# A change to a kernel

A Trainium2 kernel in Tile for eight cores. Each change is traced through the code before it is run; then its result is given, and at the end why.

## The inputs

From the reference program:

~~~python
kernel_name = 'mk_xattn_ffn_d1_seqx_r4_db638b'
~~~

The reference program's inputs, by name, type and shape, before any split over the cores:

~~~text
x: bfloat16 [16, 256, 256]
ctx_1024: bfloat16 [16, 256, 256]
L0_xattn_igate_kernel: bfloat16 [768, 8]
L0_xattn_igate_bias: bfloat16 [8]
L0_xattn_fgate_kernel: bfloat16 [768, 8]
L0_xattn_fgate_bias: bfloat16 [8]
L0_xattn_outnorm_weight: bfloat16 [8, 32]
L0_ffn_w12: bfloat16 [8, 1024, 256]
L0_ffn_w3: bfloat16 [8, 256, 512]
L0_ffn_gate_w: bfloat16 [8, 256]
~~~

## The kernel

This version passes the check below. Parts that the changes do not touch are left out, as marked.

~~~python
import math
from contextlib import ExitStack
import concourse.bass as bass
import concourse.tile as tile
from concourse import mybir
from concourse.libnrt import PhysicalAddress, get_dma_mask_from_physical, logical_to_physical_core_id
BF = mybir.dt.bfloat16
F32 = mybir.dt.float32
U32 = mybir.dt.uint32
I32 = mybir.dt.int32
ALU = mybir.AluOpType
ACT = mybir.ActivationFunctionType
AX = mybir.AxisListType
ENG = mybir.EngineType
GROUPS = [list(range(8))]
MESH = ("core_a", "core_b", "hbm")
C = 64
def input_shard_spec():
    return {
        "x": (MESH, None, None),
        "ctx_1024": (MESH, None, None),
        "L0_ffn_w12": (MESH, None, None),
        "L0_ffn_w3": (MESH, None, None),
    }
WEIGHT = {
# ... lines 26 to 266 left out
class Plan:
    LAT = {"P": 0.2, "A": 0.13, "D": 0.13, "G": 0.15}
    def __init__(self, banks, free):
        self.banks = {k: [0.0] * n for k, n in banks.items()}
        self.free = dict(free)
        self.ops, self.tiles, self.hints, self.boost = {}, {}, [], {}
    def op(self, name, eng, fn, deps=(), acq=(), uses=(), at=0.0, tail=0.0, every=False):
        assert name not in self.ops, name
        for tag, tile in acq:
            self.tiles[tile] = dict(tag=tag, users=set())
            uses = (*uses, tile)
        self.ops[name] = dict(eng=eng, fn=fn, deps=list(deps), acq=acq, uses=uses, at=at, tail=tail, every=every)
    def run(self):
        ops = self.ops
        for n, o in ops.items():
            for u in o["uses"]:
                self.tiles[u]["users"].add(n)
        succ = {n: [] for n in ops}
        for n, o in ops.items():
            for d in o["deps"]:
                succ[d].append(n)
        for a, b in self.hints:
            succ[a].append(b)
        memo = {}
        def path(n):
            if n not in memo:
                memo[n] = ops[n]["tail"] + min(ops[n]["eng"].values()) + 0.13 + max((path(m) for m in succ[n]), default=0.0)
            return memo[n]
        for n in ops:
            path(n)
        for n in ops:
            memo[n] += self.boost.get(n, 0.0)
        end, eng_of, todo = {}, {}, list(ops)
        while todo:
            cand = []
            for n in todo:
                o = ops[n]
                if any(d not in end for d in o["deps"]):
                    continue
                t = o["at"]
                t = max([t] + [min(self.banks[tag]) for tag, _ in o["acq"]])
                if t == math.inf:
                    continue
                best = None
                if o["every"]:
                    st = max([t, max(self.free.values()) - 1.0] + [end[d] for d in o["deps"]])
                    best = (st, "D", min(o["eng"].values()))
                for e, dur in () if o["every"] else o["eng"].items():
                    last = [end_ + 0.15 for u in o["uses"] for e_, end_ in self.tiles[u].get("last", {}).items() if e_ != e]
                    st = max([t, *last, self.free[e]] + [end[d] + (self.LAT[eng_of[d]] if eng_of[d] != e else 0.1 * (e != "P")) for d in o["deps"]])
                    if best is None or st + dur < best[0] + best[2]:
                        best = (st, e, dur)
                cand.append((best, n))
            assert cand, todo
            t0 = min(c[0][0] for c in cand)
            (st, e, dur), n = max((c for c in cand if c[0][0] <= t0 + 0.1), key=lambda c: memo[c[1]])
            for (s2, e2, d2), m in cand:
                if e2 == e and memo[m] > memo[n] and s2 < st + 0.5 * dur:
                    (st, e, dur), n = (s2, e2, d2), m
            o = ops[n]
            for tag, tile in o["acq"]:
                slots = self.banks[tag]
                k = slots.index(min(slots))
                slots[k] = math.inf
                self.tiles[tile]["slot"] = k
            if e == "P":
                self.idle(st - self.free[e])
            o["fn"](e, 0.0)
            self.free[e] = end[n] = st + dur
            if o["every"]:
                for k in self.free:
                    self.free[k] = max(self.free[k] + dur, st)
            eng_of[n] = e
            todo.remove(n)
            for u in o["uses"]:
                x = self.tiles[u]
                x["users"].discard(n)
                x.setdefault("last", {})[e] = st + dur
                x["end"] = max(x.get("end", 0.0), st + dur)
                if not x["users"]:
                    self.banks[x["tag"]][x["slot"]] = x["end"] + 0.1
def kernel(tc, ins, outs):
    nc = tc.nc
    V, S, G, T = nc.vector, nc.scalar, nc.gpsimd, nc.tensor
    out = outs[0]
    x, ctx = ins["x"], ins["ctx_1024"]
    pre = "L0_xattn_"
    HL = 0.5 * math.log(32.0)
    with (
        tc.sbuf_pool(name="const", bufs=1) as cp,
        tc.sbuf_pool(name="work", bufs=2) as wp,
        tc.psum_pool(name="psA", bufs=2) as psA,
        tc.psum_pool(name="psB", bufs=2) as psB,
        tc.psum_pool(name="psH", bufs=1) as psH,
        tc.psum_pool(name="psM", bufs=1) as psM,
        ExitStack() as stack,
    ):
        x_sb = cp.tile([128, 4, 256], BF, name="x_sb")
        c_sb = cp.tile([128, 4, 256], BF, name="c_sb")
        wraw = cp.tile([128, 2, 6, 8], BF, name="wraw")
        w12_sb = cp.tile([128, 8, 256], BF, name="w12_sb")
        w3_sb = cp.tile([128, 2, 512], BF, name="w3_sb")
        braw = cp.tile([48, 1], BF, name="braw")
        ow_sb = cp.tile([128, 256], BF, name="ow_sb")
        gw_sb = cp.tile([8, 256], BF, name="gw_sb")
        xv = x[:, :, :].rearrange("b (s p) d -> p b s d", p=128)
        for b in range(2):
            nc.sync.dma_start(out=x_sb[:, 2 * b : 2 * b + 2], in_=xv[:, b])
        nc.scalar.dma_start(out=c_sb[:], in_=ctx[:, :, :].rearrange("b (s p) d -> p (b s) d", p=128))
        nc.sync.dma_start(out=wraw[:, 0], in_=ins[pre + "fgate_kernel"][:, :].rearrange("(k p) n -> p k n", p=128))
        nc.sync.dma_start(out=wraw[:, 1], in_=ins[pre + "igate_kernel"][:, :].rearrange("(k p) n -> p k n", p=128))
        nc.sync.dma_start(out=w12_sb[:], in_=ins["L0_ffn_w12"][0, :, :].rearrange("(j p) d -> p j d", p=128))
        nc.sync.dma_start(out=w3_sb[:], in_=ins["L0_ffn_w3"][0, :, :].rearrange("(j p) d -> p j d", p=128))
        stack.enter_context(tc.manual_schedule(engines={ENG.DVE, ENG.PE, ENG.Activation, ENG.Pool}))
        S.preload_act_table_set("natural_log_exp_and_others")
        G.memset(braw[:], 0.0)
        for b in range(2):
            for r0, nm in ((0, "fgate_bias"), (32, "igate_bias")):
                nc.sync.dma_start(
                    out=braw[r0 + 8 * b : r0 + 8 * b + 8, 0:1], in_=ins[pre + nm][:].rearrange("(n o) -> n o", o=1)
                )
        nc.sync.dma_start(out=gw_sb[:], in_=ins["L0_ffn_gate_w"][:, :])
        nc.sync.dma_start(
            out=ow_sb[:], in_=ins[pre + "outnorm_weight"][:, :].rearrange("h d -> (h d)").partition_broadcast(128)
        )
        dif = cp.tile([128, 128], F32, name="dif")
        iotaC = cp.tile([128, C], BF, name="iotaC")
        iota8 = cp.tile([128, 2, 8], F32, name="iota8")
        d16 = cp.tile([128, 16], F32, name="d16")
        ident = cp.tile([128, 128], BF, name="ident")
        identf = cp.tile([128, 128], F32, name="identf")
        neg = cp.tile([128, 4, 128], BF, name="neg")
        tri = cp.tile([128, 128], BF, name="tri")
        cen = cp.tile([128, 128], BF, name="cen")
        bm = cp.tile([128, 4], F32, name="bm")
        zero = cp.tile([128, 1], F32, name="zero")
        ones = cp.tile([128, 1], BF, name="ones")
        most = cp.tile([1, 2], I32, name="most")
        over = cp.tile([1, 1], I32, name="over")
        sel16 = cp.tile([128, 16], F32, name="sel16")
        sel = cp.tile([128, 16, 128], BF, name="sel")
        m2 = cp.tile([128, 256], BF, name="m2")
        wz = cp.tile([128, 2, 6, 48], BF, name="wz")
        bias = cp.tile([48, 1], F32, name="bias")
        v1 = cp.tile([128, 4, 8, 33], BF, name="v1")
        cTm = [cp.tile([128, 4, 2, 256], BF, name=f"cTm{b}") for b in range(2)]
        sb_ = [cp.tile([128, 2, 4, 33], BF, name=f"sb{b}") for b in range(2)]
        st6 = cp.tile([128, 4, 6], F32, name="st6")
        mv = cp.tile([128, 4, 2], F32, name="mv")
        lnv = cp.tile([128, 4], F32, name="lnv")
        rs = cp.tile([128, 4], F32, name="rs")
        q_sb = cp.tile([128, 4, 256], BF, name="q_sb")
        cT = [cp.tile([128, 2, 256], BF, name=f"cT{b}") for b in range(2)]
        qT = [cp.tile([128, 2, 256], BF, name=f"qT{b}") for b in range(2)]
        wT = [cp.tile([128, 1024], BF, name=f"wT{k}") for k in range(3)]
        wall = [cp.tile([128, 8, 1024], BF, name=f"wall{k}") for k in range(3)]
        af = cp.tile([16, 256], F32, name="af")
        mf = cp.tile([16, 256], F32, name="mf")
        ef = cp.tile([16, 256], F32, name="ef")
        lf = cp.tile([16, 256], F32, name="lf")
        cs = cp.tile([16, 256], F32, name="cs")
        av = cp.tile([16, 256], F32, name="av")
        mm = cp.tile([16, 256], F32, name="mm")
        rr = cp.tile([16, 4, 128], F32, name="rr")
        ig = cp.tile([16, 128], F32, name="ig")
        aT = cp.tile([128, 2, 16], F32, name="aT")
        wf = cp.tile([128, 4, 16], F32, name="wf")
        gsum = cp.tile([8, 1], F32, name="gsum")
        gwc = cp.tile([8, 256], F32, name="gwc")
        gwT = cp.tile([128, 2, 8], F32, name="gwT")
        o_sb = [cp.tile([128, 2, 256], BF, name=f"o_sb{b}") for b in range(2)]
        oall = [cp.tile([128, 8, 512], BF, name=f"oall{b}") for b in range(2)]
        cc = stack.enter_context(
            tc.collective(replica_groups=GROUPS, shared_outs=[w[:] for w in wall] + [o[:] for o in oall], sems=5)
        )
        def send_weights(k):
            inc = cc.remote_dma_broadcast_einops(wall[k][:], wT[k][:], remote_sem=cc.sems[k], repeat="R p f -> S p R f")
            cc.wait_inc(cc.sems[k], inc, acquire=[wall[k][:]])
        def transp(ps, src, b):
            for dt in range(2):
                for st in range(2):
                    T.transpose(ps[:, dt, 128 * st : 128 * st + 128], src[:, 2 * b + st, 128 * dt : 128 * dt + 128], ident[:])
        def masked_keys(t):
            for b in range(2):
                for k in range(4):
                    rows, cols = slice(32 * k, 32 * k + 32), slice(128 * t, 128 * t + 128)
                    G.tensor_copy(cTm[b][rows, k, :, cols], cT[b][rows, :, cols])
        wm = psM.tile([128, 512], F32, name="rt")[:, 0:128]
        def warm(n):
            for _ in range(int(n)):
                T.matmul(wm, ident[:], ident[:], start=True, stop=True, skip_group_check=True)
        G.iota(dif[:], [[1, 128]], base=0, channel_multiplier=-1, allow_small_or_imprecise_dtypes=True)
        G.iota(d16[:], [[1, 16]], base=0, channel_multiplier=-1, allow_small_or_imprecise_dtypes=True)
        G.memset(zero[:], 0.0)
        G.memset(ones[:], 1.0)
        G.memset(wz[:], 0.0)
        G.memset(cen[:], 0.0)
        G.memset(bm[:], 0.0)
        for k in range(4):
            G.memset(cen[32 * k : 32 * k + 32, 32 * k : 32 * k + 32], -1.0 / 32.0)
            G.memset(bm[32 * k : 32 * k + 32, k : k + 1], 1.0)
        G.memset(v1[:, :, :, 32:33], 1.0)
        for b in range(2):
            for g in range(2):
                c0 = 32 * g + 8 * b
                G.tensor_copy(wz[:, b, :, c0 : c0 + 8], wraw[:, g])
        G.memset(m2[:], 0.0)
        G.memset(cTm[0][:], 0.0)
        G.memset(cTm[1][:], 0.0)
        V.tensor_scalar(ident[:], dif[:], 0.0, None, ALU.is_equal)
        warm(24)
        V.tensor_scalar(sel16[:], d16[:], 0.0, None, ALU.is_equal)
        V.scalar_tensor_tensor(sel16[:], d16[:], -32.0, sel16[:], ALU.is_equal, ALU.add)
        V.tensor_scalar(identf[:], dif[:], 0.0, None, ALU.is_equal)
        V.tensor_scalar(tri[:], dif[:], 0.0, None, ALU.is_gt)
        for i in range(4):
            V.bn_stats(st6[:, i], x_sb[:, i])
        for i in range(4):
            V.bn_aggr(mv[:, i], st6[:, i])
        S.mul(sel[:], sel16[:].unsqueeze(2).to_broadcast([128, 16, 128]), -1.0)
        S.activation(lnv[:], mv[:, :, 1], ACT.Ln, bias=1e-5)
        S.activation(rs[:], lnv[:], ACT.Exp, scale=-0.5)
        V.tensor_tensor(cen[:], cen[:], ident[:], ALU.add)
        pc = [psA.tile([128, 2, 256], BF, name="pm") for _ in range(2)]
        for b in range(2):
            transp(pc[b], c_sb, b)
        for b in range(2):
            S.copy(cT[b][:], pc[b][:])
        warm(12)
        for i in range(4):
            V.tensor_scalar(q_sb[:, i], x_sb[:, i], mv[:, i, 0:1], rs[:, i : i + 1], ALU.subtract, ALU.mult)
        gp = psM.tile([48, 256], F32, name="yp")
        pq_ = [psB.tile([128, 2, 256], BF, name="pq") for _ in range(2)]
        for b in range(2):
            transp(pq_[b], q_sb, b)
            for k in range(2, 6):
                T.matmul(gp[:], wz[:, b, k], cT[b][:, k % 2], start=(b == 0 and k == 2), stop=False)
        n = 8
        H0 = psH.tile([128, 512], F32, name="H0")
        vp = [H0[:].rearrange("p (i c) -> p i c", i=2), psH.tile([128, 2, 256], F32, name="H1")[:]]
        S.copy(qT[0][:], pq_[0][:])
        V.tensor_copy(qT[1][:], pq_[1][:])
        pw = [psA.tile([128, 1024], BF, name="pm") for _ in range(2)]
        for j in range(8):
            T.transpose(pw[0][:, 128 * j : 128 * j + 128], w12_sb[:, j, 0:128], ident[:])
        for b in range(2):
            for k in range(2):
                T.matmul(gp[:], wz[:, b, k], qT[b][:, k], start=False, stop=(n == 11))
                n += 1
        for j in range(8):
            T.transpose(pw[1][:, 128 * j : 128 * j + 128], w12_sb[:, j, 128:256], ident[:])
        halves = [slice(0, 128), slice(128, 256)]
        V.tensor_copy(bias[:], braw[:])
        V.tensor_reduce(gsum[:], gw_sb[:], AX.X, ALU.add)
        V.scalar_tensor_tensor(gwc[:], gsum[:].to_broadcast([8, 256]), -1.0 / 256.0, gw_sb[:], ALU.mult, ALU.add)
        V.tensor_copy(wT[0][:], pw[0][:])
        V.tensor_scalar(mf[:], gp[0:16], bias[0:16], 0.0, ALU.add, ALU.min)
        V.tensor_scalar(neg[:], dif[:].unsqueeze(1).to_broadcast([128, 4, 128]), 0.0, -1e30, ALU.is_lt, ALU.mult)
        for c in halves:
            S.activation(af[:, c], gp[0:16, c], ACT.Abs, bias=bias[0:16])
            S.activation(ef[:, c], af[:, c], ACT.Exp, scale=-1.0)
            S.activation(lf[:, c], ef[:, c], ACT.Ln, bias=1.0)
        S.activation(ig[:], gp[32:48, 128:256], ACT.Identity, bias=bias[32:48])
        for i in range(4):
            for dt in range(2):
                T.matmul(
                    vp[i // 2][:, i % 2, 128 * dt : 128 * dt + 128],
                    cT[i // 2][:, dt, 128 * (i % 2) : 128 * (i % 2) + 128],
                    cen[:], start=True, stop=True,
                )
        pw2 = psM.tile([128, 1024], BF, name="rt")
        for ht in range(4):
            for j in range(2):
                T.transpose(pw2[:, 256 * ht + 128 * j : 256 * ht + 128 * j + 128], w3_sb[:, j, 128 * ht : 128 * ht + 128], ident[:])
        wm = psA.tile([128, 512], F32, name="pm")[:, 0:128]
        warm(14)
        masked_keys(0)
        send_weights(0)
        masked_keys(1)
        def forget(c):
            first = cs[:, 127:128] if c.start else 0.0
            V.tensor_tensor_scan(cs[:, c], mf[:, c], lf[:, c], first, ALU.add, ALU.subtract)
            if c.start:
                V.tensor_tensor(av[:, c], ig[:], cs[:, c], ALU.subtract)
            else:
                V.scalar_tensor_tensor(av[:, c], gp[32:48, c], bias[32:48], cs[:, c], ALU.add, ALU.subtract)
        def largest(c):
            V.tensor_tensor_scan(mm[:, c], av[:, c], av[:, c], mm[:, 127:128] if c.start else -3.0e38, ALU.max, ALU.max)
        def m2_rows(c):
            V.tensor_copy(m2[0:16, c], mm[:, c])
            V.tensor_tensor(m2[32:48, c], mm[:, c], m2[0:16, c], ALU.subtract)
        forget(halves[0])
        largest(halves[0])
        m2_rows(halves[0])
        for j in range(2):
            S.copy(v1[:, 2 * j : 2 * j + 2, :, 0:32], vp[j].rearrange("p i (h d) -> p i h d", h=8))
        S.copy(wT[1][:], pw[1][:])
        S.copy(wT[2][:], pw2[:])
        send_weights(1)
        send_weights(2)
        for b in range(2):
            G.memset(sb_[b][:], 0.0)
        G.iota(iotaC[:], [[1, C]], base=-256, channel_multiplier=0, allow_small_or_imprecise_dtypes=True)
        G.iota(iota8[:, 0], [[1, 8]], base=0, channel_multiplier=0, allow_small_or_imprecise_dtypes=True)
        G.iota(
            iota8[:, 1].rearrange("p (a j) -> p a j", j=2), [[2, 4], [-1, 2]], base=1, channel_multiplier=0,
            allow_small_or_imprecise_dtypes=True,
        )
        tps = psM.tile([128, 128], F32, name="yp")
        gps = tps[:, 96:112].rearrange("p (a e) -> p a e", a=2)
        tps = tps[:, 0:96].rearrange("p (a e) -> p a e", a=6)
        for dt in range(2):
            T.transpose(gps[:, dt], gwc[:, 128 * dt : 128 * dt + 128], identf[0:8, 0:8])
        T.transpose(tps[:, 0], av[:, 0:128], identf[0:16, 0:16])
        warm(13)
        V.tensor_scalar(aT[:, 0], tps[:, 0], -HL, None, ALU.add)
        V.tensor_copy(gwT[:], gps)
        forget(halves[1])
        largest(halves[1])
        m2_rows(halves[1])
        x1 = cp.tile([128, 4, 256], F32, name="x1")
        xln = cp.tile([128, 4, 256], BF, name="xln")
        names = set()
        def sb(name, shape, dt=F32):
            return cp.tile(shape, dt, name=name)
        def tt(e, *args):
            {"D": V, "G": G}[e].tensor_tensor(*args)
        def copy(e, o_, i_):
            V.tensor_copy(o_, i_) if e == "D" else S.copy(o_, i_)
        plan = Plan(
            banks={"pm": 2, "pq": 2, "H0": 1, "H1": 1, "rt": 1, "yp": 1, "hid": 4, "sl": 4},
            free={"P": 12.64, "A": 13.1, "D": 14.15, "G": 14.1},
        )
        op = plan.op
        ps = {}
        pools = {"pm": psA, "pq": psB, "H0": psH, "H1": psH, "rt": psM, "yp": psM}
        def opens(tag, key, shape, dt=F32):
            if tag == "H0":
                ps[key] = H0[:, 0:264].rearrange("p (h d) -> p h d", h=8) if len(shape) == 3 and shape[1] == 8 else H0[:].rearrange("p (i c) -> p i c", i=2)
                return ps[key]
            ps[key] = pools[tag].tile(shape, dt, name=tag)
            return ps[key]
        def idle(t):
            tag = next((k for k in ("yp", "rt") if plan.banks[k][0] <= plan.free["P"]), None)
            if t > 0.14 and tag and "0.h03" not in ps:
                w = psM.tile([128, 512], F32, name=tag)
                for _ in range(max(1, int(0.8 * t / 0.0667))):
                    T.matmul(w[:, 0:128], ident[:], ident[:], start=True, stop=True, skip_group_check=True)
        plan.idle = idle
        ps["tps"] = tps
        M0 = mm[:, 127:128]
        plan.tiles["tps"] = dict(tag="yp", users=set(), slot=0)
        plan.banks["yp"][0] = math.inf
        def rr_(e, idle):
            V.tensor_scalar(rr[:, 0], av[:, 0:128], M0, HL, ALU.subtract, ALU.subtract)
            V.tensor_scalar(rr[:, 1], mm[:, 128:256], -1.0, M0, ALU.mult, ALU.add)
            V.scalar_tensor_tensor(rr[:, 2:4].rearrange("p a c -> p (a c)"), mm[:], -1.0, cs[:], ALU.mult, ALU.subtract)
        def rrT(e, idle):
            for st in range(4):
                T.transpose(tps[:, 2 + st], rr[:, st], identf[0:16, 0:16])
        op("avT", {"P": 0.05}, lambda e, i: T.transpose(tps[:, 1], av[:, 128:256], identf[0:16, 0:16]), uses=["tps"], at=13.8)
        op("aT1", {"D": 0.08}, lambda e, i: V.tensor_scalar(aT[:, 1], tps[:, 1], -HL, None, ALU.add), ["avT"], uses=["tps"])
        op("rr", {"D": 0.74}, rr_)
        op("rrT", {"P": 0.15}, rrT, ["rr"], uses=["tps"])
        op("wf", {"A": 0.1}, lambda e, i: S.activation(wf[:], tps[:, 2:6], ACT.Exp), ["rrT"], uses=["tps"])
        op("wfm", {"D": 0.09}, lambda e, i: V.tensor_scalar(wf[:, 2:4], wf[:, 2:4], 4e12, None, ALU.min), ["wf"])
        def attention(z):
            q = f"{z}."
            sl = slice(128 * z, 128 * z + 128)
            D = [sb(f"{q}D{g}", [128, 4, 128], BF) for g in range(4)]
            Cm = [sb(f"{q}Cm{g}", [128, 4, 128], BF) for g in range(4)]
            def state(u):
                w = f"{q}{u}"
                hd = slice(8 * u, 8 * u + 8)
                v1s = sb(w + "v1s", [128, 8, 33], BF)
                hs = sb(w + "hs", [128, 8, 33], BF)
                op(
                    w + "st1", {"D": 0.34, "G": 0.6},
                    lambda e, i: tt(e, v1s[:], v1[:, 2 * u], wf[:, 0, hd].unsqueeze(2).to_broadcast([128, 8, 33]), ALU.mult), ["wf"],
                )
                def sp(e, idle):
                    t = opens("yp", w + "sp", [128, 2, 4, 33])
                    for dt in range(2):
                        T.matmul(t[:, dt], c_sb[:, 2 * u, 128 * dt : 128 * dt + 128], v1s[:, 4 * dt : 4 * dt + 4], start=True, stop=True)
                op(w + "sp", {"P": 0.14}, sp, [w + "st1"], acq=[("yp", w + "sp")])
                def sbm(e, idle):
                    if e == "D":
                        V.tensor_tensor(
                            sb_[u][:], ps[w + "sp"][:], bm[:].unsqueeze(1).unsqueeze(3).to_broadcast([128, 2, 4, 33]), ALU.mult
                        )
                        return
                    for k in range(4):
                        S.copy(sb_[u][32 * k : 32 * k + 32, :, k], ps[w + "sp"][32 * k : 32 * k + 32, :, k])
                op(w + "sbm", {"D": 0.34, "A": 0.44}, sbm, [w + "sp"], uses=[w + "sp"])
                def hp(e, idle):
                    t = opens("yp", w + "hp", [128, 8, 33])
                    for dt in range(2):
                        T.matmul(t[:, 4 * dt : 4 * dt + 4], qT[u][:, dt, 128:256], sb_[u][:, dt], start=True, stop=True)
                op(w + "hp", {"P": 0.14}, hp, [w + "sbm"], acq=[("yp", w + "hp")])
                op(
                    w + "hs", {"D": 0.34},
                    lambda e, i: V.tensor_tensor(
                        hs[:], ps[w + "hp"][:], wf[:, 1, hd].unsqueeze(2).to_broadcast([128, 8, 33]), ALU.mult
                    ),
                    [w + "hp"], uses=[w + "hp"],
                )
                op(
                    w + "st4", {"P": 0.14},
                    lambda e, i: T.matmul(ps[f"{q}H{u}"][:, :, 0:33], ident[:], hs[:], start=False, stop=True, skip_group_check=True),
                    [w + "hs", f"{q}pv{2 * u + 1}"], uses=[f"{q}H{u}"],
                )
            for g in range(4):
                u, k = g // 2, g % 2
                def pm(e, idle, g=g, u=u, k=k):
                    p = opens("pm", f"{q}pm{g}", [128, 4, 128])
                    for j in range(4):
                        T.matmul(p[:, j], sel[:, 8 * u + 4 * k + j], m2[:, sl], start=(j == 0), stop=False, skip_group_check=True)
                    T.matmul(p[:], ident[:], neg[:], start=False, stop=True, skip_group_check=True)
                def pq(e, idle, g=g, u=u, k=k):
                    p = opens("pq", f"{q}pq{g}", [128, 4, 128])
                    for j in range(4):
                        T.matmul(p[:, j], cTm[u][:, j, k, sl], qT[u][:, k, sl], start=True, stop=True)
                def ex(e, idle, js, g=g, u=u, k=k):
                    for j in js:
                        bh = 8 * u + 4 * k + j
                        S.activation(D[g][:, j], ps[f"{q}pm{g}"][:, j], ACT.Exp, bias=aT[:, z, bh : bh + 1])
                def pv(e, idle, g=g, u=u, k=k):
                    if k == 0:
                        opens(f"H{u}", f"{q}H{u}", [128, 8, 33])
                    for j in range(4):
                        h = 4 * k + j
                        T.matmul(
                            ps[f"{q}H{u}"][:, h, 0:33], Cm[g][:, j], v1[:, 2 * u + z, h],
                            start=(h == 0), stop=(z == 0), skip_group_check=True,
                        )
                op(f"{q}pm{g}", {"P": 0.53}, pm, at=14.35 * z, acq=[("pm", f"{q}pm{g}")])
                op(f"{q}pq{g}", {"P": 0.26}, pq, acq=[("pq", f"{q}pq{g}")])
                if z == 0:
                    op(f"{q}ex{g}", {"A": 1.0}, lambda e, i, ex=ex: ex(e, i, range(4)), [f"{q}pm{g}"], uses=[f"{q}pm{g}"])
                else:
                  op(f"{q}ey{g}", {"A": 0.5}, lambda e, i, ex=ex: ex(e, i, (0, 1)), [f"{q}pm{g}", "aT1"], uses=[f"{q}pm{g}"])
                  op(f"{q}ex{g}", {"A": 0.5}, lambda e, i, ex=ex: ex(e, i, (2, 3)), [f"{q}ey{g}"], uses=[f"{q}pm{g}"])
                op(
                    f"{q}Cm{g}", {"D": 0.6}, lambda e, i, g=g: V.tensor_tensor(Cm[g][:], D[g][:], ps[f"{q}pq{g}"][:], ALU.mult),
                    [f"{q}ex{g}", f"{q}pq{g}"], uses=[f"{q}pq{g}"],
                )
                if k == 0:
                    op(f"{q}pv{g}", {"P": 0.12}, pv, [f"{q}Cm{g}"], acq=[(f"H{u}", f"{q}H{u}")])
                else:
                    op(f"{q}pv{g}", {"P": 0.12}, pv, [f"{q}Cm{g}", f"{q}pv{g - 1}"], uses=[f"{q}H{u}"])
            if z:
# ... lines 718 to 720 left out
            for t in range(2):
# ... lines 722 to 727 left out
                t_ = sb(r + "t", [128, 256])
                done = f"{q}{t}st4" if z else f"{q}pv{2 * t + 1}"
                def n1(e, idle, n=n, hk=hk, hd=hd):
                    V.scalar_tensor_tensor(n[:], ps[hk][:, :, 32], -1.0, wf[:, 2 + z, hd], ALU.mult, ALU.max)
# ... lines 732 to 740 left out
                op(r + "n2", {"D": 0.08}, lambda e, i, n=n, hk=hk: V.tensor_tensor(n[:], n[:], ps[hk][:, :, 32], ALU.max), [r + "n1"], uses=[hk])
                op(r + "n3", {"D": 0.07}, lambda e, i, n=n: V.tensor_scalar(n[:], n[:], 1e-6, 1e-3, ALU.add, ALU.mult), [r + "n2"])
                op(r + "n4", {"D": 0.08}, lambda e, i, n=n: V.tensor_tensor(n[:], n[:], n[:], ALU.mult), [r + "n3"])
                op(r + "red", {"D": 0.34}, lambda e, i, ssq=ssq, sq=sq: V.tensor_reduce(ssq[:], sq[:], AX.X, ALU.add), [r + "sq"])
                op(
                    r + "vr", {"D": 0.08},
                    lambda e, i, vr=vr, ssq=ssq, n=n: V.scalar_tensor_tensor(vr, ssq[:], 1.0 / 32.0, n[:], ALU.mult, ALU.add),
                    [r + "red", r + "n4"],
                )
# ... lines 750 to 754 left out
                op(
                    r + "t", {"D": 0.34} if z == 0 else {"D": 0.34, "G": 0.6},
                    lambda e, i, t_=t_, hw=hw, rh=rh: tt(
                        e, t_[:].rearrange("p (h d) -> p h d", h=8), hw[:], rh.unsqueeze(2).to_broadcast([128, 8, 32]), ALU.mult
                    ),
                    [r + "rh" if z == 0 else q + "rh", r + "hw"],
                )
                op(
                    r + "x1", {"D": 0.34, "G": 0.6},
                    lambda e, idle, t_=t_, i=i: tt(e, x1[:, i], t_[:], x_sb[:, i], ALU.add), [r + "t"],
                )
        def rsqrt(name, y, v, shape, deps):
            t = sb(name + "_t", shape)
            yi = y[:].bitcast(I32)
            steps = [
                lambda e, i: V.tensor_scalar(yi, v[:].bitcast(I32), 1, None, ALU.logical_shift_right),
                lambda e, i: V.tensor_scalar(yi, yi, -1.0, float(0x5F3759DF), ALU.mult, ALU.add),
            ] + 2 * [
                lambda e, i: V.tensor_tensor(t[:], y[:], y[:], ALU.mult),
                lambda e, i: V.scalar_tensor_tensor(t[:], t[:], -0.5, v[:], ALU.mult, ALU.mult),
                lambda e, i: V.scalar_tensor_tensor(y[:], t[:], 1.5, y[:], ALU.add, ALU.mult),
            ]
            for k, fn in enumerate(steps):
                last = k == len(steps) - 1
                op(name if last else f"{name}_{k}", {"D": 0.08}, fn, deps)
                deps = [f"{name}_{k}"]
        GTAG = ("pq", "pq")
        YTAG = (("yp", "H1"), ("yp", "rt"))
        def router(b):
# ... lines 784 to 793 left out
            GT = sb(q + "GT", [128, 2, 4, 128], BF)
            for t in range(2):
                r, i = f"{q}{t}.", 2 * t + b
                def xps(e, idle, t=t, i=i):
                    if t == 0:
                        opens("rt", q + "rt", [128, 2, 256])
                    p = ps[q + "rt"]
                    for dt in range(2):
                        T.transpose(p[:, t, 128 * dt : 128 * dt + 128], x1[:, i, 128 * dt : 128 * dt + 128], identf[:])
                def stats(e, idle, t=t, i=i):
                    S.activation(junk[:], x1[:, i], ACT.Copy, scale=1.0 / 256.0, accum_out=mv2[:, t, 0:1])
                    S.activation(junk[:], x1[:, i], ACT.Square, scale=1.0 / 16.0, accum_out=mv2[:, t, 1:2])
                if t == 0:
                    op(r + "xps", {"P": 0.3}, xps, [r + "x1"], acq=[("rt", q + "rt")])
                else:
                    op(r + "xps", {"P": 0.3}, xps, [r + "x1", q + "0.xps"], uses=[q + "rt"])
                op(
                    r + "xT", {"A": 0.26, "D": 0.33},
                    lambda e, i, t=t: copy(e, xT[:, t].rearrange("p a c -> p (a c)"), ps[q + "rt"][:, t]), [r + "xps"], uses=[q + "rt"],
                )
                op(r + "stats", {"A": 0.83}, stats, [r + "x1"])
            def var(e, idle):
                V.tensor_tensor(ve[:], mv2[:, :, 0], mv2[:, :, 0], ALU.mult)
                V.tensor_tensor(ve[:], mv2[:, :, 1], ve[:], ALU.subtract)
                V.tensor_scalar(ve[:], ve[:], 0.0, 1e-5, ALU.max, ALU.add)
            op(q + "var", {"D": 0.36}, var, [q + "0.stats", q + "1.stats"])
            sc = lambda: ps[q + "rt"][:, 0, 0:32].rearrange("p (a e) -> p a e", a=4)
            def sps(e, idle):
                p = sc()
                for t in range(2):
                    for dt in range(2):
                        T.matmul(p[:, t], xT[:, t, dt], gwT[:, dt], start=(dt == 0), stop=(dt == 1), skip_group_check=True)
            def mxix(e, idle):
                for t in range(2):
                    V.max(mx[:, t], sc()[:, t])
                for t in range(2):
                    V.max_index(ix[:, t], mx[:, t], sc()[:, t])
            op(q + "sps", {"P": 0.93}, sps, [q + "0.xT", q + "1.xT"], uses=[q + "rt"])
            op(q + "mxix", {"D": 0.35}, mxix, [q + "sps"], uses=[q + "rt"])
            def mk1(e, idle):
                V.tensor_tensor(
                    mk[:], iota8[:].unsqueeze(2).to_broadcast([128, 2, 2, 8]),
                    ix[:, :, 0:2].unsqueeze(3).to_broadcast([128, 2, 2, 8]), ALU.is_equal,
                )
                V.tensor_tensor(msk[:], mk[:, :, 0], mk[:, :, 1], ALU.add)
            pps = lambda: sc()[:, 2:4]
            op(q + "mk", {"D": 0.32}, mk1, [q + "mxix"])
# ... lines 841 to 844 left out
            op(
                q + "posm", {"D": 0.09},
                lambda e, i: V.scalar_tensor_tensor(posm[:], msk[:], -256.0, pps(), ALU.mult, ALU.add), [q + "pps"], uses=[q + "rt"],
            )
            for t in range(2):
# ... lines 850 to 857 left out
            if b == 0:
                def rs(e, idle):
                    S.activation(ve[:], ve[:], ACT.Ln)
                    S.activation(rs2[:], ve[:], ACT.Exp, scale=-0.5)
                op(q + "rs2", {"A": 0.3}, rs, [q + "var"])
            else:
                rsqrt(q + "rs2", rs2, ve, [128, 2], [q + "var"])
            op(
# ... lines 866 to 868 left out
            def xl(e, idle, t):
                if e == "D":
                    V.tensor_scalar(xln[:, 2 * t + b], x1[:, 2 * t + b], rs2[:, t : t + 1], nb[:, t : t + 1], ALU.mult, ALU.add)
                else:
                    S.activation(xln[:, 2 * t + b], x1[:, 2 * t + b], ACT.Identity, scale=rs2[:, t : t + 1], bias=nb[:, t : t + 1])
            for t in range(2):
                op(f"{q}{t}.xln", {"A": 0.49, "D": 0.32}, lambda e, i, t=t: xl(e, i, t), [q + "nb"])
            def dd_(e, idle):
                V.tensor_tensor(dd[:], mx[:, :, 1], mx[:, :, 0], ALU.subtract)
                V.tensor_tensor(dd[:], dd[:], rs2[:], ALU.mult)
            def pp_(e, idle):
                V.tensor_scalar(pp[:, :, 0], ee[:], -0.5, 0.5, ALU.mult, ALU.add)
                V.tensor_scalar(pp[:, :, 1], ee[:], 0.5, 0.5, ALU.mult, ALU.add)
            def tw_(e, idle):
                V.tensor_tensor(tk[:], mk[:], pp[:].unsqueeze(3).to_broadcast([128, 2, 2, 8]), ALU.mult)
                V.tensor_tensor(tw[:], tk[:, :, 0], tk[:, :, 1], ALU.add)
            op(q + "dd", {"D": 0.27}, dd_, [q + "rs2", q + "mxix"])
            op(q + "ee", {"A": 0.1}, lambda e, i: S.activation(ee[:], dd[:], ACT.Tanh, scale=0.5), [q + "dd", "tbl"])
            op(q + "pp", {"D": 0.2}, pp_, [q + "ee"])
            op(q + "tw", {"D": 0.32}, tw_, [q + "pp", q + "mk"])
            for t in range(2):
# ... lines 890 to 894 left out
                def gtp(e, idle, t=t):
                    if t == 0:
                        opens(GTAG[b], q + "gtp", [128, 2, 4, 128], BF)
                    for p in range(4):
                        T.transpose(ps[q + "gtp"][:, t, p], Gw[:, t, 2 * p : 2 * p + 2].rearrange("p e c -> p (e c)"), ident[:])
                if t == 0:
                    op(q + "0.gtp", {"P": 0.26}, gtp, [q + "0.Gw"], acq=[(GTAG[b], q + "gtp")])
                else:
                    op(q + "1.gtp", {"P": 0.26}, gtp, [q + "1.Gw", q + "0.gtp"], uses=[q + "gtp"])
            op(q + "GT", {"A": 0.9, "D": 0.6}, lambda e, i: copy(e, GT[:], ps[q + "gtp"][:]), [q + "1.gtp"], uses=[q + "gtp"])
            return Gb, GT, posm, tw
        def experts(b, Gb, GT, posm, tw):
            q = f"{b}."
            xg = sb(q + "xg", [128, 2, 4, 4, C], BF)
            for st in range(2):
                for dt in range(2):
                    g = f"{q}ga{st}{dt}"
                    tag = "pm" if dt == 0 else "pq"
                    def ga(e, idle, st=st, dt=dt, g=g, tag=tag):
                        p = opens(tag, g, [128, 4, 2, C])
                        T.matmul(p[:], xln[:, 2 * st + b, 128 * dt : 128 * dt + 128], Gb[:, st], start=True, stop=True)
                    def xgc(e, idle, st=st, dt=dt, g=g):
                        copy(e, xg[:, dt, :, 0:4:3] if st == 0 else xg[:, dt, :, 2:0:-1], ps[g][:])
                    op(g, {"P": 0.27}, ga, [f"{q}{st}.xln", f"{q}{st}.G"], acq=[(tag, g)])
                    op(f"{q}xg{st}{dt}", {"A": 0.48, "D": 0.6}, xgc, [g], uses=[g])
            for e_ in range(8):
                p, j = e_ // 2, e_ % 2
                def f1(e, idle, half, e_=e_, p=p, j=j):
                    tag = "pq" if half else "pm"
                    hp = opens(tag, f"{q}h{half}{e_}", [128, 4, 2 * C])
                    for ht in range(4):
                        for dt in range(2):
                            c0 = 512 * half + 128 * ht
                            T.matmul(
                                hp[:, ht], wall[dt][:, e_, c0 : c0 + 128],
                                xg[:, dt, p, 2 * j : 2 * j + 2].rearrange("p a c -> p (a c)"),
                                start=(dt == 0), stop=(dt == 1), skip_group_check=True,
                            )
                def f2(e, idle, e_=e_, p=p, j=j):
                    hid = ring("hid", f"{q}hid{e_}")
                    if j == 0:
                        opens(YTAG[b][p % 2], f"{q}yp{p}", [128, 2, 256])
                    for ht in range(4):
                        T.matmul(
                            ps[f"{q}yp{p}"][:, j], hid[:, ht], wall[2][:, e_, 256 * ht : 256 * ht + 256],
                            start=(ht == 0), stop=(ht == 3), skip_group_check=True,
                        )
                xd = [f"{q}xg{st}{dt}" for st in range(2) for dt in range(2)]
                order = [f"{q}h0{e_ - 1}"] if e_ else ["0.h07"] if b else []
                yorder = [f"{q}y{e_ - 1}"] if e_ else ["0.y7"] if b else []
                horder = [f"{q}hd{e_ - 1}"] if e_ else ["0.hd7"] if b else []
                op(f"{q}h0{e_}", {"P": 0.53}, lambda e, i, f1=f1: f1(e, i, 0), xd + order, acq=[("pm", f"{q}h0{e_}")], at=21.0)
                op(f"{q}h1{e_}", {"P": 0.53}, lambda e, i, f1=f1: f1(e, i, 1), [f"{q}h0{e_}"] + ([f"{q}h1{e_ - 1}"] if e_ else []), acq=[("pq", f"{q}h1{e_}")])
                op(
                    f"{q}si{e_}", {"A": 0.48},
                    lambda e, i, e_=e_: S.activation(ring("sl", f"{q}sl{e_}")[:], ps[f"{q}h0{e_}"][:], ACT.Silu),
                    [f"{q}h0{e_}"] + (["tbl"] if b == 0 and e_ == 0 else []) + ([f"{q}si{e_ - 1}"] if e_ else []),
                    uses=[f"{q}h0{e_}"], acq=[("sl", f"{q}sl{e_}")],
                )
# ... lines 954 to 962 left out
                else:
                    op(f"{q}y{e_}", {"P": 0.53}, f2, [f"{q}hd{e_}", f"{q}y{e_ - 1}"], uses=[f"{q}yp{p}", f"{q}hid{e_}"])
                    Y = sb(f"{q}Y{p}", [128, 2, 256], BF)
                    def sc(e, idle, p=p, Y=Y):
                        if p == 0:
                            opens(f"H{b}", q + "acc", [128, 2, 256])
                        for st in range(2):
                            T.matmul(
                                ps[q + "acc"][:, st], GT[:, st, p], Y[:, st],
                                start=(p == 0 and st == 0), stop=(p == 3), skip_group_check=True,
                            )
                    op(
                        f"{q}Ya{p}", {"A": 0.48, "D": 0.6}, lambda e, i, Y=Y, p=p: copy(e, Y[0:64], ps[f"{q}yp{p}"][0:64]),
                        [f"{q}y{e_}"], uses=[f"{q}yp{p}"],
                    )
                    op(
                        f"{q}Yb{p}", {"A": 0.48, "D": 0.6},
                        lambda e, i, Y=Y, p=p: copy(e, Y[64:128, 1::-1], ps[f"{q}yp{p}"][64:128]), [f"{q}y{e_}"], uses=[f"{q}yp{p}"],
                    )
                    d = [f"{q}Ya{p}", f"{q}Yb{p}", q + "GT"]
                    if p == 0:
                        op(f"{q}sc0", {"P": 0.27}, sc, d, acq=[(f"H{b}", q + "acc")])
                    else:
                        op(f"{q}sc{p}", {"P": 0.27}, sc, d + [f"{q}sc{p - 1}"], uses=[q + "acc"])
            op(
                q + "o", {"D": 0.6},
                lambda e, i: V.tensor_tensor(o_sb[b][:], x1[:, b::2], ps[q + "acc"][:], ALU.add),
                [q + "sc3", "rest"], uses=[q + "acc"],
            )
# ... lines 992 to 1013 left out
        F = dict(
# ... lines 1015 to 1017 left out
        def rest(e, idle):
            n = nc.values_load(over[0:1, 0:1], engines=[ENG.DVE, ENG.PE, ENG.Activation, ENG.Pool, ENG.SP])
            bank = lambda shape, dt=F32: psM.tile(shape, dt, name="rt")
            with tc.If(n > C):
                for b, (_, _, posm, tw) in enumerate((r0, r1)):
                    G.memset(F["Gb"], 0.0)
                    G.memset(F["Gw"], 0.0)
                    V.tensor_scalar(F["pos"][:], posm[:], -float(C), None, ALU.add)
                    V.tensor_copy(F["tw"][:], tw[:])
                    for j in range(2):
                        V.tensor_scalar(F["pos"][:, 1, j::2], posm[:, 1, 1 - j :: 2], -float(C), None, ALU.add)
                        V.tensor_copy(F["tw"][:, 1, j::2], tw[:, 1, 1 - j :: 2])
                    for t in range(2):
# ... lines 1031 to 1037 left out
                    with tc.For_i(0, 8, 1) as k:
# ... lines 1039 to 1048 left out
                        for t in range(2):
                            T.transpose(p[0 : 2 * C, t], F["Gw"][:, t, one].rearrange("p k a c -> p (k a c)"), ident[:])
                        V.tensor_copy(F["GT"][0 : 2 * C], p[0 : 2 * C])
                        for half in range(2):
# ... lines 1053 to 1060 left out
                            if half == 0:
                                S.activation(F["sl"][:], p[:], ACT.Silu)
                            else:
                                V.tensor_tensor(F["hid"][:], F["sl"][:], p[:], ALU.mult)
                        p = bank([128, 256])
# ... lines 1066 to 1072 left out
                        for t in range(2):
                            T.matmul(p[:, t], F["GT"][0 : 2 * C, t], F["y"][0 : 2 * C], start=True, stop=True, skip_group_check=True)
                        V.tensor_tensor(x1[:, b::2], x1[:, b::2], p[:], ALU.add)
        op("over", {"D": 0.08}, lambda e, i: V.tensor_reduce(over[:], most[:], AX.X, ALU.max), ["0.most", "1.most"])
        op(
# ... lines 1078 to 1081 left out
        def ring(tag, tile):
            return rings[tag][plan.tiles[tile]["slot"]]
# ... lines 1084 to 1096 left out
~~~

## The check

Each version is built for the chip and then run in the instruction-level simulator with its race detector on. The run must end, and the outputs must be finite and agree with the reference within bounds. A version can fail by a data race, a semaphore race, a deadlock, NaN or inf, wrong values, a read of memory that it has not written, or a refusal by the build. The simulator fills memory that was never written with NaN and refuses most reads of bytes that still belong to an earlier tile. Tile gives a tile its slot at its first write; tiles of one tag take their slots in the order in which the code first writes them, while other ready work may be reordered; a deadlock over slots is found when the kernel is built. The race detector takes semaphore waits and drains, with what follows from them, as order. Queue order serves between TensorE's matmuls and transposes, except in the row-tile case below; on another engine it does not order a compute instruction's write after an earlier compute instruction's read, whatever the distance. It also counts as data races, when nothing orders them, two engines on one PSUM bank and 32-partition quadrant, reads included; two matmuls from different row tiles of one tiling mode into one bank and quadrant; and two Pool instructions in which different Q7 cores both read or both write the same 16 partitions, the cores being counted from each operand's start partition. A wait on an engine's compute instruction covers its earlier compute instructions. Most reads of SBUF or PSUM bytes last written under another tensor's name are refused, padding included.

## Change 1, to the kernel above

~~~diff
--- before.py
+++ after.py
@@ -428,7 +428,7 @@
         av = cp.tile([16, 256], F32, name="av")
         mm = cp.tile([16, 256], F32, name="mm")
         rr = cp.tile([16, 4, 128], F32, name="rr")
-        ig = cp.tile([16, 128], F32, name="ig")
+        gsb = cp.tile([48, 256], F32, name="gsb")
         aT = cp.tile([128, 2, 16], F32, name="aT")
         wf = cp.tile([128, 4, 16], F32, name="wf")
         gsum = cp.tile([8, 1], F32, name="gsum")
@@ -507,26 +507,26 @@
         S.copy(qT[0][:], pq_[0][:])
         V.tensor_copy(qT[1][:], pq_[1][:])
         pw = [psA.tile([128, 1024], BF, name="pm") for _ in range(2)]
-        for j in range(8):
-            T.transpose(pw[0][:, 128 * j : 128 * j + 128], w12_sb[:, j, 0:128], ident[:])
         for b in range(2):
             for k in range(2):
                 T.matmul(gp[:], wz[:, b, k], qT[b][:, k], start=False, stop=(n == 11))
                 n += 1
+        for j in range(8):
+            T.transpose(pw[0][:, 128 * j : 128 * j + 128], w12_sb[:, j, 0:128], ident[:])
         for j in range(8):
             T.transpose(pw[1][:, 128 * j : 128 * j + 128], w12_sb[:, j, 128:256], ident[:])
         halves = [slice(0, 128), slice(128, 256)]
         V.tensor_copy(bias[:], braw[:])
         V.tensor_reduce(gsum[:], gw_sb[:], AX.X, ALU.add)
         V.scalar_tensor_tensor(gwc[:], gsum[:].to_broadcast([8, 256]), -1.0 / 256.0, gw_sb[:], ALU.mult, ALU.add)
-        V.tensor_copy(wT[0][:], pw[0][:])
-        V.tensor_scalar(mf[:], gp[0:16], bias[0:16], 0.0, ALU.add, ALU.min)
         V.tensor_scalar(neg[:], dif[:].unsqueeze(1).to_broadcast([128, 4, 128]), 0.0, -1e30, ALU.is_lt, ALU.mult)
+        S.activation(af[:], gp[0:16], ACT.Abs, bias=bias[0:16])
+        V.tensor_scalar(gsb[:], gp[:], bias[:], None, ALU.add)
+        V.tensor_scalar(mf[:], gsb[0:16], 0.0, None, ALU.min)
         for c in halves:
-            S.activation(af[:, c], gp[0:16, c], ACT.Abs, bias=bias[0:16])
             S.activation(ef[:, c], af[:, c], ACT.Exp, scale=-1.0)
             S.activation(lf[:, c], ef[:, c], ACT.Ln, bias=1.0)
-        S.activation(ig[:], gp[32:48, 128:256], ACT.Identity, bias=bias[32:48])
+        S.copy(wT[0][:], pw[0][:])
         for i in range(4):
             for dt in range(2):
                 T.matmul(
@@ -546,10 +546,7 @@
         def forget(c):
             first = cs[:, 127:128] if c.start else 0.0
             V.tensor_tensor_scan(cs[:, c], mf[:, c], lf[:, c], first, ALU.add, ALU.subtract)
-            if c.start:
-                V.tensor_tensor(av[:, c], ig[:], cs[:, c], ALU.subtract)
-            else:
-                V.scalar_tensor_tensor(av[:, c], gp[32:48, c], bias[32:48], cs[:, c], ALU.add, ALU.subtract)
+            V.tensor_tensor(av[:, c], gsb[32:48, c], cs[:, c], ALU.subtract)
         def largest(c):
             V.tensor_tensor_scan(mm[:, c], av[:, c], av[:, c], mm[:, 127:128] if c.start else -3.0e38, ALU.max, ALU.max)
         def m2_rows(c):
~~~

### Trace

1. The hunks in order.
- Tile `ig` [16,128] F32 goes and `gsb` [48,256] F32 comes, in `cp` (bufs=1).
- The four `gp` matmuls on `qT` now precede the eight transposes into `pw[0]` (psA tag `pm`).
- `V.tensor_copy(wT[0][:], pw[0][:])` leaves VectorE and becomes `S.copy(wT[0][:], pw[0][:])` after the `ef`/`lf` loop. `neg` moves ahead of the gate work. `af` becomes one Abs over 256 columns. `gsb = gp + bias` is new, `mf` reads `gsb[0:16]`, and the ScalarE write of `ig` goes.
- In `forget`, both halves now use `V.tensor_tensor(av[:, c], gsb[32:48, c], cs[:, c], ALU.subtract)`.

2. Space. `ig` took 512 bytes per partition and `gsb` takes 1024, so growth is 512 bytes. Among the large tiles are `wall` 3 x 16 KiB, `oall` 2 x 8 KiB, and `D`/`Cm` 16 x 1 KiB. The growth is small, and the left-out tiles prevent a full sum. No name `ig` remains in the printed lines: its two readers were the write and the `forget` branch, both removed.

3. Is the accumulation of `gp` still one group? The start is at `start=(b == 0 and k == 2)`. The eight ctx matmuls follow with stop=False. Then n runs 8 (b0,k0), 9 (b0,k1), 10 (b1,k0), 11 (b1,k1), with stop at 11. The moved transposes wrote `pw[0]`, a psA tile in another bank, so they neither cleared nor set bits of `gp`. The order of matmuls inside `gp` is unchanged, and all have K=128.

4. Can the moved matmuls stall PE for ever? They read `qT[0]` from `S.copy(qT[0][:], pq_[0][:])` and `qT[1]` from `V.tensor_copy(qT[1][:], pq_[1][:])`. Both depend on the `pq_` transposes, which PE issues earlier. Neither engine waits there for `pw[0]`. No cycle.

5. Slots of `pm` (two). `pc[0]`, `pc[1]` are freed by `S.copy(cT[b][:], pc[b][:])`. Then `pw[0]` and `pw[1]` are first written in that order, still. The next user is `wm = psA.tile(..., name="pm")`, first written by `warm(14)`, and it needs `pw[0]` freed. That now rests on the ScalarE copy of `wT[0]`, behind `af`, `ef`, `lf`. Those need the finished `gp` and `bias`, the copy needs the `pw[0]` transposes, and all of these PE instructions precede `warm(14)`. `bias` is written by VectorE from `braw`, with no PE dependency. The wait resolves.
The second `pm` slot is freed by `S.copy(wT[1][:], pw[1][:])`, which follows the `v1` copies on ScalarE. Those need the `vp` matmuls, issued before `warm(14)`.

6. Slot of `yp` (one). The next tile after `gp` is `tps`, first written by the `gps` transposes. `gp` must have no reader that VectorE reaches only after an instruction that needs `tps`. `V.tensor_scalar(aT[:, 0], tps[:, 0], ...)` precedes `forget(halves[1])`. If the second half read `gp`, this would be a cycle. It reads `gsb[32:48, c]`, so the last `gp` readers are `af` on ScalarE and `gsb` on VectorE, both long before. `gp` is freed earlier than before.
The transpose `T.transpose(tps[:, 0], av[:, 0:128], ...)` needs `forget(halves[0])`, which is issued on VectorE ahead of `aT`. Closed.

7. `gp` is read by ScalarE (`af`) and VectorE (`gsb`) in one bank. The Trainium skill's PSUM page counts read against read in one bank and quadrant as a collision. Here Tile orders same-bank accesses of two engines within one tensor. The kernel before the change relied on the same mechanism for `mf` on VectorE and `af` on ScalarE. `af` comes first in code, so `gsb` waits for it. `af` waits on `gp` and `bias` only, so that wait ends.

8. Are all 48 rows of `gsb` finite? `wz` is memset to zero, then columns 32g+8b..+8 are filled: 0-7, 8-15, 32-39, 40-47. Columns 16-31 stay zero, so `gp[16:32]` holds zeros written by matmul. `braw` is memset over all 48 rows before the bias DMAs fill 0-15 and 32-47, and `bias` copies all 48. Every byte is written. The [48,1] F32 scalar matches the 48 partitions of the PSUM input. One tensor input from PSUM is legal.

9. Values. `mf = min(gsb[0:16], 0)` equals min(gp+bias, 0). `af` is |gp+bias| over both halves at once, and `ef`/`lf` then go half by half. `av` was (gp+bias)-cs in the first half and `ig`-cs in the second, where `ig` held gp[32:48,128:256]+bias. Now c=0:128 and c=128:256 of `gsb` give the same numbers. `forget(halves[1])` reads `cs[:, 127:128]`, written by the first scan.

10. `V.tensor_tensor(av[:, c], gsb[32:48, c], cs[:, c], ALU.subtract)` has two SBUF tensor inputs: one starts at partition 32 (quadrant 1), the other at 0 (quadrant 0). Is it refused, or can it hang?
The Trainium skill's VectorE page says such an instruction can hang with a later one when both share a quadrant through the second read interface and no wait lies between. It also says that the vendor's back end refuses differing start partitions with NCC_IBIR297, pointer scalars included.
Hang first: `in1` is `cs`, quadrant 0. The next VectorE instruction in both halves is `largest`, whose scan reads `av`, the output just written. Tile must wait on that read-after-write, so the pair is not exposed. Tile also adds waits to later VectorE instructions that could hang with such an instruction, so it treats the form as buildable.

11. Refusal. The replaced first-half line was `V.scalar_tensor_tensor(av[:, c], gp[32:48, c], bias[32:48], cs[:, c], ...)`. Its SBUF inputs were the pointer scalar `bias` at partition 32 and `cs` at 0. By the stated comparison that differs too and would be refused, yet that version built and ran. The back-end comparison therefore does not appear to be applied in this check in the stated form. A narrower test on two tensor inputs only is not ruled out by the printed lines; that is the remaining risk.

12. `wT[0]` now has ScalarE as its writer. Its reader is `send_weights(0)`, later in code through `wT[k][:]`, and Tile tracks the tile. Copy is a filler function in every activation table set. `mf` reads `gsb` right after VectorE wrote it, and Tile gives that read its wait. `gsb`, `af` and `mf` are written once, so no write-after-read arises. The `ig` wait of VectorE on ScalarE goes with `ig`; the scans still wait for `lf`.

13. Weighing. Nothing found fails with certainty. Slots, values and initialisation close. The riskiest new access is the subtraction of operands in two quadrants: the hang closes by the dependent `largest` scan, and refusal is made unlikely by the former `bias[32:48]` with `cs`. The forecast is a pass, with a build refusal as the main alternative.

Verdict before the run: it passes the check (chance of passing: 75 in 100).

### Result

The version passed the check.

## Why change 1 passed

A near version read memory that it had not written, or went out of bounds:

~~~text
concourse.bass_interp.WorkerFailure: Worker process crashed during simulation: 6 (exit code 1), 7 (exit code 1)
Worker 6 raised RuntimeError: Attempt to read data for sbuf tensor wT0_170 (id: 47) accessed memory that's uninitialized
(The other workers' errors are in this exception's `raised`, and on stderr.)
~~~

From that version to this one:

~~~diff
--- before.py
+++ after.py
@@ -527,4 +527,5 @@
             S.activation(ef[:, c], af[:, c], ACT.Exp, scale=-1.0)
             S.activation(lf[:, c], ef[:, c], ACT.Ln, bias=1.0)
+        S.copy(wT[0][:], pw[0][:])
         for i in range(4):
             for dt in range(2):
@@ -552,5 +553,4 @@
             V.tensor_copy(m2[0:16, c], mm[:, c])
             V.tensor_tensor(m2[32:48, c], mm[:, c], m2[0:16, c], ALU.subtract)
-        S.copy(wT[0][:], pw[0][:])
         forget(halves[0])
         largest(halves[0])
~~~

The easiest place to break was the moved producer of `wT[0]`. `send_weights(0)` reads it through `cc.remote_dma_broadcast_einops(wall[k][:], wT[k][:], ...)`, with k=0. Tile builds dependencies from the tile access history in the order the code writes them, so a copy after the send cannot feed it. In this version `S.copy(wT[0][:], pw[0][:])` stands after the `ef`/`lf` loop, ahead of `send_weights(0)`. The send therefore has a write to wait for.

The near version had the same copy just before `forget(halves[0])`, below `send_weights(0)`. There the first access to `wT[0]` is the send's read. Its message names the tile: sbuf tensor `wT0_170` "accessed memory that's uninitialized", raised by worker 6; the summary lists workers 6 and 7 as crashed. The message does not print the instruction, but the send is the reader: with `repeat=` it pushes from this core's own `wT[0]`, and no other line before that copy reads the tile.

The deciding rule, order by code position, comes from the code and the language's tracking of tile accesses. `wait_inc` could not help: it makes later accesses to `wall[k]` wait and says nothing of the source.

The other new buffer holds too: `gsb` is written on all 48 rows before `mf` and `forget` read it.

The trace in hindsight. The forecast was right. Step 12 decided it: the reader of `wT[0]` is `send_weights(0)`, "later in code" than the new ScalarE copy, which is what the near version lacked. Step 13 ranked the two-quadrant subtraction as the riskiest access instead. One statement is false: step 2 says that `ig` had two readers, but it had one, the `forget` branch; the other line it names is its write. Nothing rests on that count. Step 2's "16 x 1 KiB" assumes two calls of `attention`, which stand in left-out lines. Step 11 inferred from the earlier kernel that the build would not refuse. The result settles that for this check: `gsb[32:48, c]` with `cs[:, c]` built and ran. It does not show how the vendor's back end treats the form outside this check, and it settles nothing about the hang on the chip, which was not run.

To carry over. When a change moves the copy that fills the source of a remote broadcast to another engine or place, check that it still stands before the send in code order, because a later write cannot feed an earlier read and `wait_inc` on the destination does not protect the source.
